# A change to a kernel

A Trainium2 kernel in raw Bass. Each change is traced through the code before it is run; then its result is given, and at the end why.

## The inputs

The reference program's inputs, by name, type and shape:

~~~text
x: float32 [64, 128, 256]
ctx_1024: float32 [64, 128, 256]
mask_BxS2_ik0: int32 [64, 128]
g_xattn: float32 [1]
g_ffn: float32 [1]
L0_xattn_Wq: float32 [256, 256]
L0_xattn_bq: float32 [256]
L0_xattn_Wk: float32 [256, 256]
L0_xattn_bk: float32 [256]
L0_xattn_Wv: float32 [256, 256]
L0_xattn_bv: float32 [256]
L0_ffn_Wg: float32 [8, 256]
L0_ffn_W1: float32 [8, 512, 256]
L0_ffn_W2: float32 [8, 256, 512]
L0_ffn_W3: float32 [8, 512, 256]
~~~

## The kernel

This version passes the check below. Parts that the changes do not touch are left out, as marked.

~~~python
from contextlib import ExitStack
import numpy as np
import concourse.bass as bass
from concourse import mybir
F32 = mybir.dt.float32
BF16 = mybir.dt.bfloat16
FP16 = mybir.dt.float16
F32R = mybir.dt.float32r
I32 = mybir.dt.int32
U32 = mybir.dt.uint32
ALU = mybir.AluOpType
ACT = mybir.ActivationFunctionType
AX_X = mybir.AxisListType.X
P = 128
D = 256
HEADS = 16
DH = 16
GB = 4
GT = GB * P
KD = D // P
VW = 32
EPS = 1e-5
# ... lines 23 to 26 left out
ROW = D + E
RG = 32
TILES = HEADS * RG // P
MASK_ROW, MAX_ROW = 1, RG - 1
A_K, B_K = RG - 1, RG
MAGIC = 1597463007.0
Q_SENT, K_SENT = 16 * 4, 16 * 5
LN_OPS = 16
ROUNDS = 10
DVE_CUTS, ACT_CUTS = 3, 3
# ... lines 37 to 42 stand in the diff
OT_AT = 2
R_AT, ST_AT = P, 2 * P
class Batch:
    def __init__(self, k, s, total):
# ... lines 47 to 52 left out
    def times(self, n, more=0):
        return self.k * (8 * n) + (self.s * n + more)
# ... lines 55 to 57 left out
    def tok(self):
# ... lines 59 to 65 left out
class Group:
    def __init__(self, k, p, total):
        self.k, self.p, self.total = k + p // 2, p % 2, total
    def on(self, n):
        return Group(self.k, self.p + n, self.total)
    @property
    def ok(self):
        return 0 <= 2 * self.k + self.p < self.total
    def times(self, n, more=0):
        return self.k * (2 * n) + (self.p * n + more)
    def turn(self, n, more=0):
        return self.k * n + more
    @property
    def tok(self):
        return self.k * (2 * GT) + self.p * GT
    @property
    def tile(self):
        return self.k * (2 * P) + self.p * P
def wait(eng, sem, value):
    if value > 0:
        eng.wait_ge(sem, value)
class Chain:
    def __init__(self, eng, sem, base=0):
        self.eng, self.sem, self.base, self.n = eng, sem, base, 0
    def link(self, ins):
        ins.then_inc(self.sem, 1)
        self.n += 1
        self.eng.wait_ge(self.sem, self.base + self.n)
def attention(nc, ctx, w, x, ctx_t, mask, g_x, wq, bq, wk, bk, wv, bv, wg_t, out, rows, scores_t,
              mask_bias):
    n_tok = x.shape[0]
    NB = n_tok // P
    NG = NB // GB
    def sb(name, shape, dt=F32):
        return ctx.enter_context(nc.sbuf_tensor(name, shape, dt))
    def sem(name):
        return ctx.enter_context(nc.semaphore(name))
    def bank(name, dt=F32):
        return ctx.enter_context(nc.psum_tensor(name, [P, 512], dt))
    ident = w["ident"]
    w_raw = [sb(f"w_raw_{i}", [P, KD, D]) for i in "kqv"]
    w_hi = [sb(f"w_hi_{i}", [P, KD, D], F32R) for i in "kqv"]
    w_lo = [sb(f"w_lo_{i}", [P, KD, D], F32R) for i in "kqv"]
    wg_sb = sb("wg_sb", [P, KD, GB, E])
    bq_sb, bk_sb = sb("bq_sb", [P, KD]), sb("bk_sb", [P, KD])
    bv_sb = sb("bv_sb", [P, D])
    gx_raw, gx = sb("gx_raw", [P, 1]), sb("gx", [P, 1])
    mask_nat = sb("mask_nat", [NB, P], I32)
    bias_nat = sb("bias_nat", [NB, P])
    x_in = [sb(f"x_in{p}", [P, GB, D]) for p in range(2)]
    c_t = sb("c_t", [P, KD, GT])
# ... lines 117 to 122 stand in the diff
    q_val, k_val = sb("q_val", [P, KD, GT]), sb("k_val", [P, KD, GT])
    q_st = [sb(f"q_st{p}", [P, TILES, GT]) for p in range(2)]
    k_st = [sb(f"k_st{p}", [P, TILES, GT]) for p in range(2)]
    v_aug = [sb(f"v_aug{p}", [P, GB, HEADS, VW]) for p in range(2)]
# ... lines 127 to 130 left out
    o_n_last = sb("o_n_last", [P, D])
    rden, rden_g, o_n = sb("rden", [P, HEADS]), sb("rden_g", [P, HEADS]), sb("o_n", [P, D])
    x_res = [sb(f"x_res{p}", [P, GB, D]) for p in range(2)]
    x2 = [sb(f"x2_{p}", [P, GB, D]) for p in range(2)]
    stats2 = sb("stats2", [P, 6])
    mv2 = [sb(f"mv2_{p}", [P, GB, 2]) for p in range(2)]
    v2, y2, t2 = sb("v2", [P, GB]), sb("y2", [P, GB]), sb("t2", [P, GB])
    nm2 = sb("nm2", [P, GB])
    v3, y3, t3, nm3 = sb("v3", [P, GB]), sb("y3", [P, GB]), sb("t3", [P, GB]), sb("nm3", [P, GB])
# ... lines 140 to 149 left out
    a_ps = [bank(f"a_ps{i}") for i in range(2)]
    b_ps = [bank(f"b_ps{i}") for i in range(2)]
    pv_ps = bank("pv_ps")
    f_ps = bank("f_ps")
    m_ps = bank("m_ps")
    o_ps = bank("o_ps")
    s_wq, s_wk, s_wv, s_misc = sem("s_wq"), sem("s_wk"), sem("s_wv"), sem("s_misc")
    s_ones, s_zero, s_rows1 = sem("s_ones"), sem("s_zero"), sem("s_rows1")
    s_bias, s_bias_st, s_gx = sem("s_bias"), sem("s_bias_st"), sem("s_gx")
# ... lines 159 to 162 left out
    s_mv1, s_ln1, s_xn = sem("s_mv1"), sem("s_ln1"), sem("s_xn")
    s_st1 = sem("s_st1")
    f_done = sem("f_done")
    f_free = [sem(f"f_free{i}") for i in range(2)]
    q_done, k_done = sem("q_done"), sem("k_done")
    s_q = [sem(f"s_q{p}") for p in range(2)]
    s_k = [sem(f"s_k{p}") for p in range(2)]
# ... lines 170 to 172 left out
    b_done, exp_done, pv_done, pv_out = sem("b_done"), sem("exp_done"), sem("pv_done"), sem("pv_out")
# ... lines 174 to 178 left out
    s_out = [sem(f"s_out{p}") for p in range(2)]
    s_row, s_scr, rm_done = w["s_row"], w["s_scr"], w["rm_done"]
    s_const, s_turn, s_same_ps, s_same = sem("s_const"), sem("s_turn"), sem("s_same_ps"), sem("s_same")
# ... lines 182 to 187 stand in the diff
    def steps(eng, step):
        for g in range(NG):
            for j in range(GB):
# ... lines 191 to 193 left out
    def group(n):
        return Group(n // 2, n % 2, NG)
    def first(g):
        return 2 * g.k + g.p == 0
    def at_last(b, g, j):
# ... lines 199 to 206 stand in the diff
            def load_const(dst, src, ready):
                sp.dma_start(dst, src).then_inc(ready, 16)
            def square(m):
                return m.rearrange("(k p) n -> p k n", p=P)
            def over_rows(v):
                return v.rearrange("(a n) -> a n", a=1).to_broadcast([P, v.shape[0]])
            def load_x(g):
                if g.ok:
                    wait(sp, s_xn, g.times(4, -4))
                    sp.dma_start(x_in[g.p][:], x[bass.ds(g.tok, GT), :].rearrange("(t p) d -> p t d", p=P)).then_inc(s_x[g.p], 16)
            def load_c(g):
                if g.ok:
                    wait(sp, cl_done, g.times(KD))
                    sp.dma_start(c_t[:], ctx_t[:, bass.ds(g.tok, GT)].rearrange("(k p) t -> p k t", p=P)).then_inc(s_c, 16)
            def load_mask(g):
                if g.ok:
                    wait(sp, f_free[1], g.times(4, -6))
                    sp.dma_start(mask_b[g.p][:], mask.rearrange("b (a s) -> a (b s)", a=1)[:, bass.ds(g.tok, GT)].to_broadcast([P, GT])).then_inc(s_mask[g.p], 16)
            def spread(st, val, m, s):
                return st[0:P:2, 2 * m + s, :], val[s:P:2, m, :]
            def stack_q(g):
                if not g.ok:
                    return
                wait(sp, b_done, g.times(16, -16))
                for m in range(KD):
                    sp.wait_ge(q_done, g.times(2, m + 1))
# ... lines 233 to 249 stand in the diff
                    sp.dma_start(x_res[g.p][:], x[bass.ds(g.tok, GT), :].rearrange("(t p) d -> p t d", p=P)).then_inc(s_res[g.p], 16)
            def max_rows(b):
                if b.ok:
                    sp.wait_ge(neg_done, b.times(1, 1))
                    sp.dma_start(q_st[b.group.p][MAX_ROW:P:RG, :, b.j * P:(b.j + 1) * P], neg_m[b.s % 2][:]).then_inc(s_m[b.s % 2], 16)
            def store_x2(g):
                if g.ok:
                    sp.wait_ge(x2_done, g.times(4, 4))
                    sp.dma_start(out[bass.ds(g.tok, GT), :].rearrange("(t p) d -> p t d", p=P), x2[g.p][:]).then_inc(s_out[g.p], 16)
            def store_rows(g):
                if g.ok:
                    sp.wait_ge(st_out, g.times(1, 1))
# ... lines 262 to 289 stand in the diff
                if b.j == 0:
                    if first(g):
                        load_c(g.on(2))
                        load_x(g.on(2))
                        load_mask(g.on(2))
# ... lines 295 to 298 left out
                if b.j == 2:
                    stack_q(g.on(1))
                    store_rows(g.on(-3))
                    load_x(g.on(3))
                if b.j == 3:
                    load_c(g.on(3))
                    load_mask(g.on(3))
# ... lines 306 to 310 left out
            for p in range(2):
                sp.wait_ge(s_out[p], 16 * (NG // 2))
            sp.wait_ge(s_rows1, 16 * 2)
# ... lines 314 to 326 stand in the diff
                for _ in range(3):
                    c.link(pool.tensor_tensor(t[:], y[:], y[:], ALU.mult))
                    c.link(pool.tensor_tensor(t[:], t[:], v[:], ALU.mult))
                    c.link(pool.tensor_scalar(t[:], t[:], -0.5, 1.5, ALU.mult, ALU.add))
                    c.link(pool.tensor_tensor(y[:], y[:], t[:], ALU.mult))
            def scales(c, mv, v, y, t, nm):
                rsqrt(c, mv[:, :, 1], v, y, t)
                c.link(pool.tensor_tensor(t[:], mv[:, :, 0], y[:], ALU.mult))
                c.link(pool.tensor_scalar(nm[:], t[:], -1.0, None, ALU.mult))
                assert c.n == LN_OPS
            def ln1(g):
# ... lines 338 to 344 stand in the diff
                    wait(pool, xn2_done, g.times(4))
                    scales(Chain(pool, ln2, g.times(LN_OPS)), mv2[g.p], v2, y2, t2, nm2)
            def context_lo(g):
                if g.ok:
                    wait(pool, f_done, g.times(8, -8))
# ... lines 350 to 352 left out
            def add_rows(b):
                if b.ok:
# ... lines 355 to 360 left out
                    pool.tensor_tensor(x2[g.p][:, b.j, :], o_n[:], x_res[g.p][:, b.j, :], ALU.add).then_inc(x2_done, 1)
            def search_consts():
                c = Chain(pool, s_turn)
# ... lines 364 to 367 left out
                                          pattern=[[E, GB]], channel_multiplier=-1))
                for i in range(CUTS):
                    pool.memset(nth[:, i:i + 1], i + 1.0).then_inc(s_const, 1)
# ... lines 371 to 378 stand in the diff
                add_rows(b.back(4))
                if b.j == 1:
                    ln1(g.on(2))
# ... lines 382 to 385 left out
                if at_last(b, 0, 0):
# ... lines 387 to 389 left out
            ln2_scales(group(NG - 2))
            add_rows(batch(NB - 3))
            add_rows(batch(NB - 2))
# ... lines 393 to 399 stand in the diff
                    act.activation(xn_hi[:, k, :], f_bank(g, k)[:], ACT.Copy).then_inc(xh_done, 1)
            def weights_hi(i, ready):
                act.wait_ge(ready, 32)
                act.activation(w_hi[i][:], w_raw[i][:], ACT.Copy).then_inc(wh_done, 1)
            def context_hi(g):
                if g.ok:
                    act.wait_ge(s_c, g.times(16, 16))
                    wait(act, f_done, g.times(8, -8))
                    for k in range(KD):
                        act.activation(c_hi[g.p][:, k, :], c_t[:, k, :], ACT.Copy).then_inc(ch_done, 1)
            def q_out(g, m):
                if g.ok:
                    f_wait(g, 4 + m)
# ... lines 413 to 424 stand in the diff
                        act.activation(xn[:, t, :], x_in[g.p][:, t, :], ACT.Identity, bias=nm1[:, t:t + 1],
                                       scale=y1[:, t:t + 1]).then_inc(s_xn, 1)
            def exp(b, q, ps=b_ps):
                if b.ok:
                    act.wait_ge(b_done, b.times(4, q + 1))
# ... lines 430 to 432 left out
                    act.activation(p_t[b.s % 2][:, 4 * r:4 * r + 4, :], ps[q % 2][:].rearrange("p (h s) -> p h s", s=P),
                                   ACT.Exp, scale=SCALE).then_inc(exp_done, 1)
            def negate(b):
                if b.ok:
                    act.wait_ge(mt_done, b.times(1, 1))
                    wait(act, s_m[b.s % 2], b.turn(2, 16))
                    act.activation(neg_m[b.s % 2][:], m_ps[0:HEADS, 0:P], ACT.Copy, scale=-1.0).then_inc(neg_done, 1)
            def pv_copy(b, ps=pv_ps):
                if b.ok:
                    act.wait_ge(pv_done, b.times(1, 1))
                    wait(act, ot_done, b.times(1, -1))
                    act.activation(o_t[b.s % 2][:], ps[:].rearrange("p (a s) -> p a s", s=P), ACT.Copy).then_inc(pv_out, 1)
            def normalise2(g, ts):
                if g.ok:
                    act.wait_ge(ln2, g.times(LN_OPS, LN_OPS))
                    wait(act, s_row[g.p], g.turn(16))
                    for t in ts:
                        act.activation(row[g.p][:, t, 0:D], x2[g.p][:, t, :], ACT.Identity, bias=nm2[:, t:t + 1],
                                       scale=y2[:, t:t + 1]).then_inc(xn2_done, 1)
            def xt2_copy(g, k, ps=pv_ps):
                if g.ok:
                    act.wait_ge(xt2_done, g.times(2, k + 1))
                    wait(act, r_done, g.times(1))
                    act.activation(xn2_t[:, k, :], ps[:], ACT.Copy).then_inc(xt2_out, 1)
            def router_out(g):
# ... lines 458 to 477 stand in the diff
                    xt2_copy(g.on(-3), b.j)
                exp(b.back(2), 0)
                negate(b.back(1))
                exp(b.back(2), 1)
                if b.j == 0:
                    if first(g):
# ... lines 484 to 497 left out
                    q_out(f, 0)
                    normalise2(g.on(-2), (0, 1))
                if b.j == 2:
# ... lines 501 to 506 stand in the diff
                for t in ts:
                    act.activation(row[1][:, t, 0:D], x2[1][:, t, :], ACT.Identity, bias=nm3[:, t:t + 1],
                                   scale=y3[:, t:t + 1]).then_inc(n_act, 1)
            def last_turned():
                act.wait_ge(xt_last, 1)
                act.wait_ge(r_done, NG - 1)
                act.activation(xn2_t[:, 0, :], pv_ps[:], ACT.Copy).then_inc(xo_act, 1)
# ... lines 514 to 516 left out
            xt2_copy(group(NG - 3), 1, f_ps)
# ... lines 518 to 521 left out
            for q in range(4):
                exp(batch(NB - 1), q, b_ps if q < 2 else a_ps)
            pv_copy(batch(NB - 2))
            pv_copy(batch(NB - 1), f_ps)
            normalise2(group(NG - 2), range(GB))
            xt2_copy(group(NG - 2), 0, b_ps[1])
            xt2_copy(group(NG - 2), 1, a_ps[1])
            last_rows((0, 2))
            router_out(group(NG - 2))
            last_turned()
            router_out(group(NG - 1))
            act.wait_ge(s_const, CUTS)
# ... lines 534 to 546 stand in the diff
                for t in ts:
                    dve.bn_aggr(mv1[:, t, :], stats1[:, t, :]).then_inc(s_mv1, 1)
            def weights_rest(i):
                dve.wait_ge(wh_done, i + 1)
                dve.tensor_tensor(w_lo[i][:], w_raw[i][:], w_hi[i][:].bitcast(F32), ALU.subtract).then_inc(wl_done, 1)
            def xn_rest(g, k):
                if g.ok:
                    dve.wait_ge(xh_done, g.times(2, k + 1))
# ... lines 555 to 568 stand in the diff
                    dve.wait_ge(f_done, g.times(8, 7 + i))
                    if i == 0:
# ... lines 571 to 577 stand in the diff
                if b.ok:
                    dve.wait_ge(a_done, b.times(4, q + 1))
                    if q == 0:
                        wait(dve, mt_done, b.times(1, -1))
                    dve.tensor_reduce(m_sb[b.s % 2][:, 4 * q:4 * q + 4], a_ps[q % 2][:].rearrange("p (h s) -> p h s", s=P),
                                      AX_X, ALU.max).then_inc(max_done, 1)
            def row_scores(g):
                if g.ok:
                    dve.wait_ge(st_done, g.times(1, 1))
                    dve.tensor_copy(row[g.p][:, :, D:ROW],
                                    m_ps[:, ST_AT:ST_AT + P].rearrange("p (t e) -> p t e", e=VW)[:, :, 0:E]).then_inc(st_out, 1)
# ... lines 589 to 594 left out
            def again():
                dve.wait_ge(w["s_id"], 2)
                dve.tensor_copy(expert_of[:].rearrange("p (n e) -> p n e", e=E),
                                ident[0:E, 0:E].unsqueeze(1).to_broadcast([E, CHUNKS, E])).then_inc(s_again, 1)
                dve.tensor_copy(row_of[:].rearrange("p (n e) -> p n e", e=VW),
                                ident[0:VW, 0:VW].unsqueeze(1).to_broadcast([VW, GB, VW])).then_inc(s_again, 1)
            def of_turns():
                dve.wait_ge(s_same_ps, 1)
                dve.tensor_copy(turn[:], m_ps[:, R_AT + P:R_AT + P + GB]).then_inc(s_same, 1)
                dve.tensor_copy(same[:], m_ps[:, R_AT:R_AT + P]).then_inc(s_same, 1)
                dve.tensor_scalar(same_act[:], m_ps[:, R_AT:R_AT + P], -0.5, 0.0, ALU.mult, ALU.add).then_inc(s_same, 1)
                dve.tensor_scalar(off_expert[:], m_ps[:, R_AT:R_AT + P], 1.0, BIG, ALU.subtract, ALU.mult).then_inc(s_same, 1)
            folds = [0]
            def fold(v0, v1, u):
# ... lines 609 to 611 left out
                if u == 0:
                    dve.tensor_scalar(to, by_turn[:, v0:v1, 0, :], turn[:, 0:1], 0.0, ALU.mult, ALU.add).then_inc(s_fold, 1)
                else:
                    dve.scalar_tensor_tensor(out=to, in0=by_turn[:, v0:v1, u, :], scalar=turn[:, u:u + 1], in1=to,
                                             op0=ALU.mult, op1=ALU.add).then_inc(s_fold, 1)
# ... lines 617 to 626 left out
            def first_cuts():
                c = Chain(dve, s_bound, 2)
                dve.tensor_scalar(low[0][:], own_ends[:, 1:2], -1.0, None, ALU.mult).then_inc(s_low, 1)
# ... lines 630 to 634 left out
                dve.tensor_scalar(cuts[:, 0:CUTS], nth[:], steps_[:, 0:1], low[0][:, 0:1], ALU.mult, ALU.add).then_inc(s_cut, 1)
                dve.tensor_copy(cuts[:, SLOTS - 1:SLOTS], low[0][:]).then_inc(s_top, 1)
            def divide(b, ps=o_ps):
# ... lines 638 to 642 left out
                dve.reciprocal(rden[:], o[:, :, DH]).then_inc(rd_done, 1)
            def scale_out(b, ps=o_ps, to=o_n):
# ... lines 645 to 647 left out
                dve.tensor_scalar(rden_g[:], rden[:], gx[:, 0:1], None, ALU.mult).then_inc(rg_done, 1)
# ... lines 649 to 651 left out
                o = ps[:].rearrange("p (h v) -> p h v", v=VW)
                dve.tensor_tensor(to[:].rearrange("p (h d) -> p h d", d=DH), o[:, :, 0:DH],
                                  rden_g[:].unsqueeze(2).to_broadcast([P, HEADS, DH]), ALU.mult).then_inc(ot_out, 1)
            def row_stats(b):
                if not b.ok:
                    return
                g = b.group
                dve.wait_ge(x2_done, b.times(1, 1))
                wait(dve, mv2_done, b.times(1))
                dve.bn_stats(stats2[:], x2[g.p][:, b.j, :]).then_inc(st2_done, 1)
# ... lines 662 to 688 stand in the diff
                    if first(b.group):
                        xn_rest(f, 0)
                    xn_rest(f, 1)
# ... lines 692 to 714 left out
                if at_last(b, 0, 1):
                    of_turns()
                for u in range(GB):
                    if at_last(b, NG - 1, u):
# ... lines 719 to 721 left out
            def add_last():
                b = batch(NB - 1)
                dve.wait_ge(ot_out, NB)
                dve.wait_ge(s_res[1], b.group.turn(16, 16))
# ... lines 726 to 741 stand in the diff
                    dve.tensor_scalar(row[1][:, t, 0:D], x2[1][:, t, :], y3[:, t:t + 1], nm3[:, t:t + 1], ALU.mult,
                                      ALU.add).then_inc(n_dve, 1)
            def last_turned():
                dve.wait_ge(xt_last, 2)
                dve.wait_ge(r_done, NG - 1)
                dve.tensor_copy(xn2_t[:, 1, :], o_ps[:]).then_inc(xo_dve, 1)
# ... lines 748 to 765 left out
            divide(batch(NB - 1), b_ps[0])
            scale_out(batch(NB - 1), b_ps[0], o_n_last)
# ... lines 768 to 773 left out
            last_turned()
            fold_last(2)
            first_cuts()
# ... lines 777 to 790 stand in the diff
                else:
                    pe.wait_ge(f_free[1 - i], g.times(4, (u - 1) // 2 + 1))
                if u < 2:
                    pe.wait_ge(s_xn, g.times(4, 4))
                    for t in range(GB):
                        mm = pe.transpose(ps[:, t * P:(t + 1) * P], xn[:, t, u * P:(u + 1) * P], ident[:])
                elif u < 6:
                    w_, hi, lo = (0, c_hi[g.p], c_lo[g.p]) if u < 4 else (1, xn_hi, xn_lo)
                    if first(g):
                        pe.wait_ge(wl_done, w_ + 1)
# ... lines 801 to 808 stand in the diff
                        mm = pe.matmul(ps[:], a[w_][:, k, cols], x_[:, k, :], start=(n == 0), stop=(n == len(passes_) - 1))
                else:
                    if first(g):
                        pe.wait_ge(wl_done, 3)
                    for t in range(2):
                        tok = slice((2 * (u - 6) + t) * P, (2 * (u - 6) + t + 1) * P)
                        passes_ = [(x_[g.p], a, k) for x_, a in ((c_hi, w_hi), (c_hi, w_lo), (c_lo, w_hi)) for k in range(KD)]
                        for n, (x_, a, k) in enumerate(passes_):
                            mm = pe.matmul(ps[:, t * D:(t + 1) * D], x_[:, k, tok], a[2][:, k, :], start=(n == 0), stop=(n == len(passes_) - 1))
                mm.then_inc(f_done, 1)
            def scores(b, x):
                back = b.back(2)
                if b.ok:
                    g = b.group
                    if x == 0 and b.j == 0:
                        pe.wait_ge(s_q[g.p], g.turn(Q_SENT, Q_SENT))
                        pe.wait_ge(s_k[g.p], g.turn(K_SENT, K_SENT))
# ... lines 826 to 830 left out
                for t in range(TILES):
                    for i in range(2):
                        if b.ok:
                            r, tok = RG * (2 * x + i), slice(b.j * P, (b.j + 1) * P)
# ... lines 835 to 839 left out
                    for i in range(2):
                        if back.ok:
                            r, tok = RG * (2 * (1 - x) + i), slice(back.j * P, (back.j + 1) * P)
# ... lines 843 to 845 left out
                            if t == TILES - 1:
                                mm.then_inc(b_done, 1)
            def values(b, q, back, ps=pv_ps):
                if not b.ok:
                    return
                if q == 0:
                    if b.j in (1, 2) and back.ok:
                        pe.wait_ge(xt2_out, back.times(2, b.j))
                    pe.wait_ge(f_free[1], b.group.times(4, 4))
                    pe.wait_ge(f_free[0], b.group.times(4, 4))
# ... lines 856 to 880 left out
            def scores_back(g, b):
                if g.ok:
                    pe.wait_ge(r_out, g.times(1, 1))
                    m_free(b)
                    pe.transpose(m_ps[:, ST_AT:ST_AT + P], scores_of(g), ident[:]).then_inc(st_done, 1)
            def turns(b):
                pe.wait_ge(s_turn, 3)
                pe.wait_ge(s_again, 2)
                pe.wait_ge(f_free[1], 4)
                m_free(b)
                pe.matmul(m_ps[:, R_AT:R_AT + P], expert_of[:], expert_of[:], start=True, stop=True)
                pe.matmul(m_ps[:, R_AT + P:R_AT + P + GB], row_of[:], in_turn[:], start=True, stop=True).then_inc(s_same_ps, 1)
# ... lines 893 to 897 left out
            def max_t(b):
                use, g = b.back(1), b.group.on(-3)
                if use.ok:
                    if use.k + use.s == 0:
                        pe.wait_ge(f_free[1], 4)
# ... lines 903 to 908 left out
                    pe.transpose(m_ps[0:HEADS, 0:P], m_sb[use.s % 2][:], ident[:]).then_inc(mt_done, 1)
# ... lines 910 to 927 left out
            def last_scores(b, x):
# ... lines 929 to 932 left out
                ps, p, tok = (b_ps, a_ps)[x], b.group.p, slice(b.j * P, (b.j + 1) * P)
                for t in range(TILES):
                    for i in range(2):
# ... lines 936 to 938 left out
                        if t == TILES - 1:
                            mm.then_inc(b_done, 1)
            def last_back():
                pe.wait_ge(pv_out, NB - 1)
                pe.wait_ge(ot_out, NB - 1)
                for t in range(GB):
                    pe.wait_ge((n_act, n_dve)[t % 2], t // 2 + 1)
                    for k, ps in enumerate((pv_ps, o_ps)):
                        mm = pe.transpose(ps[:, t * P:(t + 1) * P], row[1][:, t, k * P:(k + 1) * P], ident[:])
                        if t == GB - 1:
                            mm.then_inc(xt_last, 1)
            def last_router():
                pe.wait_ge(r_out, NG - 1)
                for k in range(KD):
                    pe.wait_ge((xo_act, xo_dve)[k], 1)
                    for t in range(GB):
# ... lines 955 to 967 stand in the diff
                    front(g.on(1), 0)
                front(g.on(1), 2 * b.j + 1)
                for q in range(4):
# ... lines 971 to 987 left out
            pe.wait_ge(f_free[0], 4 * NG)
            pe.wait_ge(f_free[1], 4 * NG)
# ... lines 990 to 1017 left out
def choose_and_run(nc, ctx, w, rows, scores_t, g_f, w1_t, w3_t, w2_t, out):
# ... lines 1019 to 1024 left out
    NG = n_tok // GT
# ... lines 1026 to 1031 left out
    def sb(name, shape, dt=F32):
        return ctx.enter_context(nc.sbuf_tensor(name, shape, dt))
    def sem(name):
        return ctx.enter_context(nc.semaphore(name))
# ... lines 1036 to 1056 left out
    before, tile_diff, from_last = sb("before", [TP, TP], FP16), sb("tile_diff", [TP, TP], FP16), sb("from_last", [TP, TP], FP16)
# ... lines 1058 to 1102 left out
    s_xg = [[sem(f"s_xg{p}_{h}") for h in range(HT)] for p in range(2)]
# ... lines 1104 to 1110 left out
    def sync(sp):
# ... lines 1112 to 1119 left out
        sp.dma_start(gf_raw[:], g_f.rearrange("(a n) -> a n", a=1).to_broadcast([P, 1])).then_inc(s_g, 16)
# ... lines 1121 to 1135 left out
    def gpsimd(pool):
# ... lines 1137 to 1150 left out
        c.link(pool.affine_select(out=less_half[:, 0:T], in_=less_half[:, 0:T], compare_op=ALU.is_ge, fill=0.0,
                                  base=T - 1, pattern=[[0, T]], channel_multiplier=-1))
        c.link(pool.affine_select(out=less_half[:, T:TP], in_=less_half[:, T:TP], compare_op=ALU.is_ge, fill=0.0,
                                  base=-T, pattern=[[0, T]], channel_multiplier=1))
        c.link(pool.affine_select(out=less_before[:], in_=less_half[:], compare_op=ALU.is_ge, fill=0.0, base=-1,
                                  pattern=[[1, TP]], channel_multiplier=-1))
        c.link(pool.tensor_scalar(before[:], less_before[:], -1.0, 0.0, ALU.mult, ALU.add))
        c.link(pool.memset(from_last[:], 0.0))
        c.link(pool.affine_select(out=from_last[:], in_=from_last[:], compare_op=ALU.not_equal, fill=1.0, base=1,
                                  pattern=[[-1, TP]], channel_multiplier=1))
        c.link(pool.memset(from_last[:, T:T + 1], 0.0))
        c.link(pool.memset(tile_diff[:], 0.0))
        c.link(pool.affine_select(out=tile_diff[:], in_=tile_diff[:], compare_op=ALU.not_equal, fill=1.0, base=0,
                                  pattern=[[-1, TP]], channel_multiplier=1))
# ... lines 1165 to 1173 left out
        def gather(e, halves):
# ... lines 1175 to 1181 left out
            for h in halves:
                pool.wait_ge(s_idx, HT * e + h + 1)
                for st in range(h * TT, (h + 1) * TT):
                    pool.indirect_dma_start(xg[e % 2][:, st, :], None, rows[:, :],
                                            bass.IndirectOffsetOnAxis(ap=idx[e % 2][:, st:st + 1], axis=0)).then_inc(s_xg[e % 2][h], 16)
        def add(e):
# ... lines 1188 to 1190 left out
            for st in range(ST):
                pool.wait_ge(y_out, ST * e + st + 1)
                pool.indirect_dma_start(out[:, :], bass.IndirectOffsetOnAxis(ap=idx_add[e % 2][:, st:st + 1], axis=0),
                                        y[st][:], None, compute_op=ALU.add).then_inc(s_add[st], 16)
# ... lines 1195 to 1201 left out
    def scalar(act):
# ... lines 1203 to 1211 left out
        def weights_hi(e, i):
            if e < E:
                act.wait_ge(s_w[e % 2], 48 * (e // 2) + 48)
                if i < 2:
                    wait(act, h3_done, HID * (e - 1))
                else:
                    wait(act, y_done, ST * (e - 1))
                act.activation(w_hi[e % 2][i][:], raw_w[e % 2][i][:], ACT.Copy).then_inc(w_hi_done, 1)
# ... lines 1220 to 1225 left out
        def weigh(e):
            if e < E:
                act.wait_ge(s_raw, e + 1)
                wait(act, s_wt, e)
                act.activation(e_s[:], raw_s[:], ACT.Exp, bias=neg_top[:, e:e + 1], accum_out=sum_s[:]).then_inc(s_es, 1)
# ... lines 1231 to 1239 left out
        def y_copy(e, st):
# ... lines 1241 to 1243 left out
            act.activation(y[st][:], y_ps[st % 2][:, 0:D], ACT.Copy, scale=weight[e % 2][:, st:st + 1]).then_inc(y_out, 1)
# ... lines 1245 to 1249 left out
        act.activation(gf[:], gf_raw[:], ACT.Tanh).then_inc(s_gf, 1)
# ... lines 1251 to 1271 left out
    def vector(dve):
# ... lines 1273 to 1278 left out
        def top(r):
# ... lines 1280 to 1286 left out
            if r == 2:
                dve.wait_ge(s_top, 3)
                dve.tensor_scalar(neg_top[:], top_all[:], -1.0, None, ALU.mult).then_inc(s_top, 1)
# ... lines 1290 to 1294 left out
        def next_base(r):
            if r == ROUNDS - 1:
                return
            if r > 0:
                dve.scalar_tensor_tensor(out=low[r % 2][:], in0=passes[:, r - 1:r], scalar=steps[:, r - 1:r], in1=low[1 - r % 2][:],
                                         op0=ALU.mult, op1=ALU.add).then_inc(s_low, 1)
                dve.wait_ge(s_low, r + 1)
            dve.tensor_scalar(base[:], nth[:], steps[:, r + 1:r + 2], low[r % 2][:, 0:1], ALU.mult, ALU.add).then_inc(s_base, 1)
        def decide(r):
# ... lines 1304 to 1307 left out
            if r < ROUNDS - 1:
                dve.wait_ge(s_base, r + 1)
                dve.scalar_tensor_tensor(out=cuts[:, CUTS * (r + 1):CUTS * (r + 2)], in0=steps[:, r:r + 1].to_broadcast([P, CUTS]),
                                         scalar=passes[:, r:r + 1], in1=base[:], op0=ALU.mult, op1=ALU.add).then_inc(s_cut, 1)
# ... lines 1312 to 1613 left out
    with nc.Block() as block:
        @block.sync
        def _(sp):
            sync(sp)
        @block.gpsimd
        def _(pool):
            gpsimd(pool)
        @block.scalar
        def _(act):
            scalar(act)
        @block.vector
        def _(dve):
            vector(dve)
        @block.tensor
        def _(pe):
            tensor(pe)
def build(nc, x, ctx_t, mask, g_x, g_f, wq, bq, wk, bk, wv, bv, wg_t, w1_t, w3_t, w2_t, out):
# ... lines 1631 to 1633 left out
    mask_bias = nc.dram_tensor("mask_scratch", (1, n_tok), F32, kind="Internal").ap()
    with ExitStack() as whole:
        w = {"ident": whole.enter_context(nc.sbuf_tensor("ident", [P, P], F32)),
             "sc": whole.enter_context(nc.sbuf_tensor("sc", [P, n_tok // CHUNKS], F32)),
             "rm": whole.enter_context(nc.sbuf_tensor("rm", [P, 2, n_tok // GT], F32)),
             "nth": whole.enter_context(nc.sbuf_tensor("nth", [P, CUTS], F32)),
             "powers": whole.enter_context(nc.sbuf_tensor("powers", [P, ROUNDS], F32)),
             "steps": whole.enter_context(nc.sbuf_tensor("steps", [P, ROUNDS], F32)),
             "cuts": whole.enter_context(nc.sbuf_tensor("cuts", [P, SLOTS], F32)),
             "low": [whole.enter_context(nc.sbuf_tensor(f"low{i}", [P, 1], F32)) for i in range(2)],
             "ends": whole.enter_context(nc.sbuf_tensor("ends", [P, 2], F32)),
             "same": whole.enter_context(nc.sbuf_tensor("same", [P, P], FP16)),
             "same_act": whole.enter_context(nc.sbuf_tensor("same_act", [P, P], FP16)),
             "xg": [whole.enter_context(nc.sbuf_tensor(f"xg{p}", [P, n_tok // E // P, ROW], F32)) for p in range(2)],
             "s_id": whole.enter_context(nc.semaphore("s_id")),
             "s_ends": whole.enter_context(nc.semaphore("s_ends")),
             "s_cut": whole.enter_context(nc.semaphore("s_cut")),
             "s_low": whole.enter_context(nc.semaphore("s_low")),
             "s_top": whole.enter_context(nc.semaphore("s_top")),
             "s_sign": whole.enter_context(nc.semaphore("s_sign")),
             "s_scr": whole.enter_context(nc.semaphore("s_scr")),
             "s_row": [whole.enter_context(nc.semaphore(f"s_row{p}")) for p in range(2)],
             "rm_done": whole.enter_context(nc.semaphore("rm_done")),
# ... lines 1657 to 1700 left out
~~~

## The check

Each version is built for the chip and then run in the instruction-level simulator with its race detector on. The run must end, and the outputs must be finite and agree with the reference within bounds. A version can fail by a data race, a semaphore race, a deadlock, NaN or inf, wrong values, a read of memory that it has not written, or a refusal by the build. The simulator fills memory that was never written with NaN and refuses most reads of bytes that still belong to an earlier tile.

## Change 1, to the kernel above

~~~diff
--- before.py
+++ after.py
@@ -37,6 +37,7 @@
 CUTS = DVE_CUTS + ACT_CUTS
 SLOTS = CUTS * ROUNDS + 2
 SEEN = 14
+WARM = 20
 LAST_OPS = 12
 CHUNKS = P // E
 BIG = 1e30
@@ -117,6 +118,7 @@
     c_hi = [sb(f"c_hi{p}", [P, KD, GT], F32R) for p in range(2)]
     c_lo = [sb(f"c_lo{p}", [P, KD, GT], F32R) for p in range(2)]
     mask_b = [sb(f"mask_b{p}", [P, GT], I32) for p in range(2)]
+    warm = sb("warm", [P, 512], BF16)
     stats1, mv1 = sb("stats1", [P, GB, 6]), sb("mv1", [P, GB, 2])
     v1, y1, t1, nm1 = sb("v1", [P, GB]), sb("y1", [P, GB]), sb("t1", [P, GB]), sb("nm1", [P, GB])
     xn, xn_hi, xn_lo = sb("xn", [P, GB, D]), sb("xn_hi", [P, KD, GT], F32R), sb("xn_lo", [P, KD, GT], F32R)
@@ -182,6 +184,7 @@
     s_fold, s_ends, s_bcast, s_bound, s_low = sem("s_fold"), w["s_ends"], sem("s_bcast"), sem("s_bound"), w["s_low"]
     s_cut, s_top = w["s_cut"], w["s_top"]
     s_again, rg_done = sem("s_again"), sem("rg_done")
+    s_warm, s_ln0, s_vones = sem("s_warm"), sem("s_ln0"), sem("s_vones")
     ln2_last, n_act, n_dve = sem("ln2_last"), sem("n_act"), sem("n_dve")
     xt_last, xo_act, xo_dve = sem("xt_last"), sem("xo_act"), sem("xo_dve")
     expert_of, row_of = sb("expert_of", [E, P]), sb("row_of", [VW, P])
@@ -199,8 +202,12 @@
         return 2 * b.group.k + b.group.p == g and b.j == j
     def scores_of(g):
         return scores_all[:, bass.ds(g.tile, P)]
-    def f_bank(g, i):
-        return m_ps if i == 1 and first(g) else f_ps
+    def f_bank(g, u):
+        if first(g):
+            return (f_ps, m_ps, a_ps[0], a_ps[1], b_ps[0], b_ps[1], pv_ps, o_ps)[u]
+        return f_ps
+    def f_place(g, u):
+        return (2, 3, 0, 1, 4, 5, 6, 7)[u] if first(g) else u
     with nc.Block() as block:
         @block.sync
         def _(sp):
@@ -233,17 +240,20 @@
                     for s in range(2):
                         to, from_ = spread(q_st[g.p], q_val, m, s)
                         sp.dma_start(to, from_).then_inc(s_q[g.p], 16)
+            def mask_row(g):
+                wait(sp, b_done, g.times(16, -16))
+                sp.dma_start(k_st[g.p][MASK_ROW:P:RG, :, :],
+                             mask_bias[0:1, bass.ds(g.tok, GT)].unsqueeze(1).to_broadcast([P // RG, TILES, GT])).then_inc(s_k[g.p], 16)
             def stack_k(g):
                 if not g.ok:
                     return
-                wait(sp, b_done, g.times(16, -16))
+                if not first(g):
+                    mask_row(g)
                 for m in range(KD):
                     sp.wait_ge(k_done, g.times(2, m + 1))
                     for s in range(2):
                         to, from_ = spread(k_st[g.p], k_val, m, s)
                         sp.dma_start(to, from_).then_inc(s_k[g.p], 16)
-                sp.dma_start(k_st[g.p][MASK_ROW:P:RG, :, :],
-                             mask_bias[0:1, bass.ds(g.tok, GT)].unsqueeze(1).to_broadcast([P // RG, TILES, GT])).then_inc(s_k[g.p], 16)
             def residual(g):
                 if g.ok:
                     wait(sp, x2_done, g.times(4, -4))
@@ -262,28 +272,23 @@
                     sp.dma_start(rows[bass.ds(g.tok, GT), :].rearrange("(t p) d -> p t d", p=P), row[g.p]).then_inc(s_row[g.p], 16)
             load_x(Group(0, 0, NG))
             load_c(Group(0, 0, NG))
+            load_const(mask_nat[:], mask, s_misc)
+            load_x(Group(0, 1, NG))
             load_mask(Group(0, 0, NG))
-            load_const(w_raw[0][:], square(wk), s_wk)
-            load_const(bk_sb[:], bk, s_wk)
-            load_const(mask_nat[:], mask, s_misc)
-            load_const(w_raw[1][:], square(wq), s_wq)
-            load_const(bq_sb[:], bq, s_wq)
-            load_const(w_raw[2][:], square(wv), s_wv)
-            load_const(bv_sb[:], over_rows(bv), s_wv)
-            load_x(Group(0, 1, NG))
-            sp.wait_ge(s_bias, 1)
-            sp.dma_start(mask_bias.rearrange("a (b s) -> (a b) s", s=P), bias_nat[:]).then_inc(s_bias_st, 16)
-            sp.wait_ge(s_bias_st, 16)
             sp.wait_ge(s_ones, 4)
             for p in range(2):
                 load_const(k_st[p][MAX_ROW:P:RG, :, :], q_st[p][MAX_ROW:P:RG, :, :], s_rows1)
+            sp.wait_ge(s_bias, 1)
+            sp.dma_start(mask_bias.rearrange("a (b s) -> (a b) s", s=P), bias_nat[:]).then_inc(s_bias_st, 16)
+            load_c(Group(0, 1, NG))
+            sp.wait_ge(s_bias_st, 16)
+            mask_row(Group(0, 0, NG))
             stack_k(Group(0, 0, NG))
+            stack_q(Group(0, 0, NG))
+            load_mask(Group(0, 1, NG))
+            load_const(gx_raw[:], over_rows(g_x), s_misc)
             for u in range(GB):
                 load_const(wg_sb[:, :, u, :], square(wg_t), s_misc)
-            load_const(gx_raw[:], over_rows(g_x), s_misc)
-            load_c(Group(0, 1, NG))
-            load_mask(Group(0, 1, NG))
-            stack_q(Group(0, 0, NG))
             def step(sp, b):
                 g = b.group
                 max_rows(b.back(1))
@@ -314,13 +319,12 @@
         @block.gpsimd
         def _(pool):
             for p in range(2):
-                pool.memset(v_aug[p][:], 0.0).then_inc(s_zero, 1)
-            for p in range(2):
                 pool.memset(k_st[p][:], 0.0).then_inc(s_ones, 1)
             pool.memset(ident[:], 0.0).then_inc(w["s_id"], 1)
             pool.wait_ge(w["s_id"], 1)
             pool.affine_select(out=ident[:], in_=ident[:], compare_op=ALU.not_equal, fill=1.0, base=0,
                                pattern=[[-1, P]], channel_multiplier=1).then_inc(w["s_id"], 1)
+            pool.memset(v_aug[0][:], 0.0).then_inc(s_zero, 1)
             def rsqrt(c, var, v, y, t):
                 c.link(pool.tensor_scalar(v[:], var, EPS, None, ALU.add))
                 c.link(pool.tensor_scalar(y[:].bitcast(I32), v[:].bitcast(I32), -0.5, MAGIC, ALU.mult, ALU.add))
@@ -338,7 +342,7 @@
                 if g.ok:
                     pool.wait_ge(s_mv1, g.times(4, 4))
                     wait(pool, s_xn, g.times(4))
-                    scales(Chain(pool, s_ln1, g.times(LN_OPS)), mv1, v1, y1, t1, nm1)
+                    scales(Chain(pool, s_ln1, g.times(LN_OPS, -LN_OPS)), mv1, v1, y1, t1, nm1)
             def ln2_scales(g):
                 if g.ok:
                     pool.wait_ge(mv2_done, g.times(4, 4))
@@ -371,8 +375,8 @@
                 for r in range(ROUNDS):
                     pool.memset(powers[:, r:r + 1], (1.0 + 2.0 ** -20) / float(CUTS + 1) ** (r + 1)).then_inc(s_const, 1)
             context_lo(Group(0, 0, NG))
-            ln1(Group(0, 0, NG))
             ln1(Group(0, 1, NG))
+            pool.memset(v_aug[1][:], 0.0).then_inc(s_zero, 1)
             context_lo(Group(0, 1, NG))
             def step(pool, b):
                 g = b.group
@@ -393,7 +397,7 @@
         @block.scalar
         def _(act):
             def f_wait(g, u):
-                act.wait_ge(f_done, g.times(8, u + 1))
+                act.wait_ge(f_done, g.times(8, f_place(g, u) + 1))
             def xn_t_out(g, k):
                 if g.ok:
                     f_wait(g, k)
@@ -413,12 +417,15 @@
                     if m == 0:
                         last = g.on(-1)
                         wait(act, s_q[last.p], last.turn(Q_SENT, Q_SENT))
-                    act.activation(q_val[:, m, :], f_bank(g, m)[:], ACT.Identity, bias=bq_sb[:, m:m + 1]).then_inc(f_free[m], 1)
+                    act.activation(q_val[:, m, :], f_bank(g, 4 + m)[:], ACT.Identity, bias=bq_sb[:, m:m + 1]).then_inc(f_free[m], 1)
                     act.wait_ge(f_free[m], g.times(4, 3))
                     act.sem_inc(q_done, 1)
             def normalise(g, ts):
                 if g.ok:
-                    act.wait_ge(s_ln1, g.times(LN_OPS, LN_OPS))
+                    if first(g):
+                        act.wait_ge(s_ln0, LAST_OPS)
+                    else:
+                        act.wait_ge(s_ln1, g.times(LN_OPS))
                     wait(act, f_done, g.times(8, -6))
                     act.wait_ge(s_x[g.p], g.turn(16, 16))
                     for t in ts:
@@ -458,20 +465,24 @@
                 if g.ok:
                     act.wait_ge(r_done, g.times(1, 1))
                     act.activation(scores_of(g), m_ps[:, R_AT:R_AT + P], ACT.Copy).then_inc(r_out, 1)
+            def load_weights(i, m, bias, v):
+                act.dma_start(w_raw[i][:], m.rearrange("(k p) n -> p k n", p=P)).then_inc((s_wk, s_wq, s_wv)[i], 16)
+                act.dma_start(bias[:], v).then_inc((s_wk, s_wq, s_wv)[i], 16)
+            load_weights(0, wk, bk_sb, bk)
+            load_weights(1, wq, bq_sb, bq)
+            load_weights(2, wv, bv_sb, bv.rearrange("(a n) -> a n", a=1).to_broadcast([P, D]))
             g = Group(0, 0, NG)
             context_hi(g)
             weights_hi(0, s_wk)
+            weights_hi(1, s_wq)
             normalise(g, range(GB))
-            weights_hi(1, s_wq)
             weights_hi(2, s_wv)
             for k in range(KD):
                 xn_t_out(g, k)
+            normalise(Group(0, 1, NG), range(GB))
             for m in range(KD):
                 q_out(g, m)
-            normalise(Group(0, 1, NG), range(GB))
             context_hi(Group(0, 1, NG))
-            act.wait_ge(s_misc, 16 * 6)
-            act.activation(gx[:], gx_raw[:], ACT.Tanh).then_inc(s_gx, 1)
             def step(act, b):
                 g, f = b.group, b.group.on(1)
                 if b.j < 2:
@@ -501,6 +512,9 @@
                     normalise(g.on(2), range(GB))
                 if b.j == 3:
                     xn_t_out(g.on(2), 0)
+                if at_last(b, 0, 2):
+                    act.wait_ge(s_misc, 16 * 6)
+                    act.activation(gx[:], gx_raw[:], ACT.Tanh).then_inc(s_gx, 1)
             def last_rows(ts):
                 act.wait_ge(ln2_last, LAST_OPS)
                 act.wait_ge(s_row[1], group(NG - 1).turn(16))
@@ -534,13 +548,14 @@
             act.activation(sign_junk[:], nth[:], ACT.Sign).then_inc(w["s_sign"], 1)
         @block.vector
         def _(dve):
+            dve.memset(warm[:], 0.0).then_inc(s_warm, 1)
             for p in range(2):
                 dve.memset(q_st[p][:], 1.0).then_inc(s_ones, 1)
             def stats(g, ts):
                 if not g.ok:
                     return
                 dve.wait_ge(s_x[g.p], g.turn(16, 16))
-                wait(dve, s_ln1, g.times(LN_OPS))
+                wait(dve, s_ln1, g.times(LN_OPS, -LN_OPS))
                 for t in ts:
                     dve.bn_stats(stats1[:, t, :], x_in[g.p][:, t, :]).then_inc(s_st1, 1)
                 dve.wait_ge(s_st1, g.times(4, ts[-1] + 1))
@@ -555,14 +570,14 @@
                     dve.tensor_tensor(xn_lo[:, k, :], f_bank(g, k)[:], xn_hi[:, k, :].bitcast(F32), ALU.subtract).then_inc(f_free[k], 1)
             def make_k(g, m):
                 if g.ok:
-                    dve.wait_ge(f_done, g.times(8, 3 + m))
+                    dve.wait_ge(f_done, g.times(8, f_place(g, 2 + m) + 1))
                     dve.wait_ge(s_mask[g.p], g.turn(16, 16))
                     if m == 0:
                         last = g.on(-1)
                         wait(dve, s_k[last.p], last.turn(K_SENT, K_SENT))
-                    dve.scalar_tensor_tensor(out=k_val[:, m, :], in0=f_bank(g, m)[:], scalar=bk_sb[:, m:m + 1],
+                    dve.scalar_tensor_tensor(out=k_val[:, m, :], in0=f_bank(g, 2 + m)[:], scalar=bk_sb[:, m:m + 1],
                                              in1=mask_b[g.p][:], op0=ALU.add, op1=ALU.mult).then_inc(f_free[m], 1)
-                    dve.wait_ge(f_free[m], g.times(4, 2))
+                    dve.wait_ge(f_free[m], g.times(4, 1 if first(g) else 2))
                     dve.sem_inc(k_done, 1)
             def make_v(g, i):
                 if g.ok:
@@ -571,7 +586,7 @@
                         wait(dve, pv_done, g.times(4, -4))
                     for t in range(2):
                         ins = dve.tensor_tensor(v_aug[g.p][:, 2 * i + t, :, 0:DH],
-                                                f_bank(g, i)[:, t * D:(t + 1) * D].rearrange("p (h d) -> p h d", d=DH),
+                                                f_bank(g, 6 + i)[:, t * D:(t + 1) * D].rearrange("p (h d) -> p h d", d=DH),
                                                 bv_sb[:].rearrange("p (h d) -> p h d", d=DH), ALU.add)
                     ins.then_inc(f_free[i], 1)
             def maximum(b, q):
@@ -662,27 +677,41 @@
                 dve.wait_ge(st2_done, b.times(1, 1))
                 wait(dve, ln2, g.times(LN_OPS, -LN_OPS))
                 dve.bn_aggr(mv2[g.p][:, b.j, :], stats2[:]).then_inc(mv2_done, 1)
+            def scales_of(c, mean, var, v, y, t, nm):
+                c.link(dve.tensor_scalar(v[:], var, EPS, None, ALU.add))
+                c.link(dve.tensor_scalar(y[:].bitcast(I32), v[:].bitcast(I32), -0.5, MAGIC, ALU.mult, ALU.add))
+                for _ in range(3):
+                    c.link(dve.tensor_tensor(t[:], y[:], y[:], ALU.mult))
+                    c.link(dve.scalar_tensor_tensor(out=t[:], in0=t[:], scalar=-0.5, in1=v[:], op0=ALU.mult, op1=ALU.mult))
+                    c.link(dve.scalar_tensor_tensor(out=y[:], in0=t[:], scalar=1.5, in1=y[:], op0=ALU.add, op1=ALU.mult))
+                c.link(dve.scalar_tensor_tensor(out=nm[:], in0=mean, scalar=-1.0, in1=y[:], op0=ALU.mult, op1=ALU.mult))
+                assert c.n == LAST_OPS
+            def v_ones(p):
+                dve.wait_ge(s_zero, p + 1)
+                dve.memset(v_aug[p][:, :, :, DH:DH + 1], 1.0).then_inc(s_vones, 1)
             g = Group(0, 0, NG)
             stats(g, range(GB))
-            dve.wait_ge(s_zero, 2)
-            for p in range(2):
-                dve.memset(v_aug[p][:, :, :, DH:DH + 1], 1.0).then_inc(s_zero, 1)
+            dve.wait_ge(s_mv1, GB)
+            scales_of(Chain(dve, s_ln0), mv1[:, :, 0], mv1[:, :, 1], v1, y1, t1, nm1)
             dve.wait_ge(s_misc, 16)
             dve.tensor_scalar(bias_nat[:], mask_nat[:], -1.0, MASKED, ALU.add, ALU.mult).then_inc(s_bias, 1)
             weights_rest(0)
-            for k in range(KD):
-                xn_rest(g, k)
+            stats(Group(0, 1, NG), range(GB))
             weights_rest(1)
             for m in range(KD):
                 make_k(g, m)
+            for k in range(KD):
+                xn_rest(g, k)
             weights_rest(2)
+            v_ones(0)
             dve.wait_ge(s_wv, 32)
             for i in range(2):
                 make_v(g, i)
-            stats(Group(0, 1, NG), range(GB))
-            dve.wait_ge(s_gx, 1)
+            v_ones(1)
             def step(dve, b):
                 f = b.group.on(1)
+                if at_last(b, 1, 0):
+                    dve.wait_ge(s_gx, 1)
                 maximum(b, 0)
                 maximum(b, 1)
                 if b.j == 0:
@@ -726,16 +755,7 @@
                 dve.tensor_tensor(x2[1][:, b.j, :], o_n_last[:], x_res[1][:, b.j, :], ALU.add).then_inc(x2_done, 1)
             def last_scales():
                 dve.wait_ge(mv2_done, NB)
-                c = Chain(dve, ln2_last)
-                mean, var = mv2[1][:, :, 0], mv2[1][:, :, 1]
-                c.link(dve.tensor_scalar(v3[:], var, EPS, None, ALU.add))
-                c.link(dve.tensor_scalar(y3[:].bitcast(I32), v3[:].bitcast(I32), -0.5, MAGIC, ALU.mult, ALU.add))
-                for _ in range(3):
-                    c.link(dve.tensor_tensor(t3[:], y3[:], y3[:], ALU.mult))
-                    c.link(dve.scalar_tensor_tensor(out=t3[:], in0=t3[:], scalar=-0.5, in1=v3[:], op0=ALU.mult, op1=ALU.mult))
-                    c.link(dve.scalar_tensor_tensor(out=y3[:], in0=t3[:], scalar=1.5, in1=y3[:], op0=ALU.add, op1=ALU.mult))
-                c.link(dve.scalar_tensor_tensor(out=nm3[:], in0=mean, scalar=-1.0, in1=y3[:], op0=ALU.mult, op1=ALU.mult))
-                assert c.n == LAST_OPS
+                scales_of(Chain(dve, ln2_last), mv2[1][:, :, 0], mv2[1][:, :, 1], v3, y3, t3, nm3)
             def last_rows(ts):
                 dve.wait_ge(s_row[1], group(NG - 1).turn(16))
                 for t in ts:
@@ -777,14 +797,13 @@
             fold_last(3)
         @block.tensor
         def _(pe):
-            pe.wait_ge(w["s_id"], 2)
             def front(g, u):
                 if not g.ok:
                     return
                 i = u % 2
-                ps = f_bank(g, i)
+                ps = f_bank(g, u)
                 if first(g):
-                    wait(pe, f_free[i], u // 2)
+                    pass
                 elif u == 0:
                     wait(pe, f_free[0], g.times(4))
                     wait(pe, f_free[1], g.times(4))
@@ -801,8 +820,9 @@
                     if u < 4:
                         pe.wait_ge(cl_done, g.times(KD, KD))
                     else:
-                        pe.wait_ge(f_free[0], g.times(4, 1))
-                        pe.wait_ge(f_free[1], g.times(4, 1))
+                        turned = 2 if first(g) else 1
+                        pe.wait_ge(f_free[0], g.times(4, turned))
+                        pe.wait_ge(f_free[1], g.times(4, turned))
                     cols = slice(i * P, (i + 1) * P)
                     passes_ = [(a, x_, k) for a, x_ in ((w_hi, hi), (w_lo, hi), (w_hi, lo)) for k in range(KD)]
                     for n, (a, x_, k) in enumerate(passes_):
@@ -955,13 +975,21 @@
                         mm = pe.matmul(m_ps[VW * t:VW * (t + 1), R_AT:R_AT + P], wg_sb[:, k, :, :].rearrange("p u e -> p (u e)"), xn2_t[:, k, t * P:(t + 1) * P],
                                        start=(k == 0), stop=(k == KD - 1))
                 mm.then_inc(r_done, 1)
-            for u in range(8):
+            pe.wait_ge(s_warm, 1)
+            for n in range(WARM):
+                pe.matmul(pv_ps[:], warm[:, 0:P], warm[:], start=True, stop=True)
+            for u in (2, 3, 0, 1, 4, 5, 6, 7):
+                if u == 0:
+                    pe.wait_ge(w["s_id"], 2)
                 front(Group(0, 0, NG), u)
             pe.wait_ge(s_rows1, 16 * 2)
-            pe.wait_ge(s_zero, 4)
-            pe.wait_ge(s_misc, 16 * 6)
+            pe.wait_ge(s_vones, 1)
             def step(pe, b):
                 g = b.group
+                if at_last(b, 1, 3):
+                    pe.wait_ge(s_vones, 2)
+                if at_last(b, 3, 0):
+                    pe.wait_ge(s_misc, 16 * 6)
                 scores(b, 0)
                 max_t(b)
                 if b.j == 0 and first(g):
~~~

### Trace

1. Hunks, in order.
- WARM=20.
- `warm` is [P,512] BF16, 1 KiB per partition.
- New semaphores: s_warm, s_ln0, s_vones.
- f_bank gives group 0 eight separate banks, and f_place maps u to its issue place.
- mask_row is split from stack_k (k_st, s_k).
- The SP prologue is reordered (mask_nat, x1, k_st copies, bias, c1, mask_b[1], gx, wg).
- Pool: the v_aug memsets move, and the ln1 chain base drops by LN_OPS.
- ACT: f_wait uses f_place; q_out reads bank 4+m; normalise waits s_ln0 for group 0; the weights load from ACT's queue; gx moves into step (0,2).
- DVE: warm memset; the stats wait shifts; make_k and make_v use new banks; scales_of and v_ones are added; the prologue order changes.
- PE: the f_free wait for group 0 becomes `pass`; `turned`=2; warm matmuls; order 2,3,0,1,4,5,6,7; s_vones and s_misc waits are placed in steps.

2. Warm matmuls. DVE writes `warm` and increments s_warm; PE waits for 1, so the bytes exist. Operands are bf16 [128,128] and [128,512], and the output is one fp32 bank, pv_ps. The next writer of pv_ps is front(0,6) on the same PE, with `start` on its first pass. TensorE matmuls complete in program order, so the leftover sum is not exposed.

3. s_k with mask_row. For group 0, the k_st memset, the copy into rows 31, 63.. and mask_row's rows 1, 33.. are disjoint or follow `sp.wait_ge(s_ones, 4)`; the DRAM source follows s_bias_st 16. The mask row now increments s_k before k_done. Could it feed an older wait on s_k[p]? For group g+2, SP has already passed stack_k(g+1), whose k_done follows DVE's wait on s_k of g. PE's use of g is covered by b_done at 16(g+2)-16. Both earlier waits are past, so full counts of 80 stay unambiguous.

4. s_misc. DVE waits 16 for mask_nat. The other five loads follow `sp.wait_ge(s_bias, 1)`, which DVE raises after that wait. Total 96 equals 16*6. Each weight semaphore receives two DMAs and is waited at 32, its full count.

5. LN1. Group 0: DVE waits s_mv1 at 4, then does 2 + 9 + 1 = 12 links = LAST_OPS, and normalise waits s_ln0 12. Group 1: stats has threshold 16-16=0, but the DVE chain has already finished reading mv1. Pool's ln1(1) waits s_mv1 8 and s_xn 4, so y1 and nm1 of group 0 have been consumed. Its base is 0, ending at 16, which is normalise's threshold. Group 2 stats waits 16. The numbers agree.

6. xn reuse. normalise(1) waits f_done at 8-6=2. With the new order, 2 means only fronts 2 and 3, not the transposes. Does it overwrite xn under them? On ACT, `xn_t_out(g, k)` for k=0,1 comes first, and f_wait uses f_place 2 and 3, thresholds 3 and 4. Both transposes are complete before that write.

7. f_done thresholds for group 0: make_k waits 1, 2; xn_t_out 3, 4; q_out 5, 6; make_v 7, 8. They match PE's order. Banks: a_ps holds K, f_ps/m_ps the transposes, b_ps Q, pv_ps/o_ps V. Later scores wait on full s_q and s_k, which follow the Q and K reads if q_done is truthful; values waits both f_free at 4, and front(1,0) does too.

8. f_free[m] in group 0. The four increments on f_free[0] are make_k(0,0), xn_rest(0,0), q_out(0,0) and make_v(0,0). DVE order makes make_k first and xn_rest second. make_k's wait of 1 is met only by itself. Front 4 needs xn_lo, hence `turned`=2. Could ACT or make_v supply that 2? Both depend on f_done above 4, hence on front 4, so 2 means xn_rest. load_mask(2)'s f_free[1]>=2 likewise implies make_k is done.

9. Third increment: q_out does `act.activation(q_val..., ...).then_inc(f_free[m], 1)`, then `act.wait_ge(f_free[m], g.times(4, 3))`, then `act.sem_inc(q_done, 1)`. The value 3 is meant to prove q_out's own write complete. Formerly `wait(pe, f_free[i], u // 2)` held front 6 until f_free[0] reached 3, so make_v could not run before q_out. That line is now `pass`.

10. Does another line order make_v(0,0) after q_out(0,0)?
- Front 6 waits wl_done 3 (DVE weights_rest(2)) and PE order after fronts 4, 5; it has c_lo from front 2's wait. None depend on q_out.
- make_v waits f_done 7, s_wv, and `wait(dve, pv_done, g.times(4, -4))`, which is negative and skipped.
- DVE before it runs v_ones(0), which waits s_zero 1, from Pool's early memset.
- ACT meanwhile runs `normalise(Group(0, 1, NG), range(GB))` before q_out, held by Pool's 16-link chain and doing four activations.

So f_free[0] can go 2 → 3 by make_v while q_out's activation is still unfinished or unissued. For m=1, make_v(0,1) waits f_done 8 and has the same freedom.

11. Consequence. The wait at 3 can be met by either of two unordered increments, on ACT and DVE. If make_v's arrives first, ACT signals q_done while q_val may still be in the pipeline; stack_q's DMA then reads q_val with nothing ordering it. ACT issue order does not show completion. In groups 1 and up, front 6 waits `f_free[1 - i]` at 4g+(5//2+1)=4g+3 and front 7 waits f_free[0] at 4g+4. Front 6 therefore follows q_out(g,1) and, by ACT order, q_out(g,0); the ambiguity is confined to group 0.

12. Remaining places. v_ones(0) precedes make_v(0) and PE waits s_vones 1; s_vones 2 comes at step (1,3), and gx is produced in ACT's step (0,2) with DVE waiting at (1,0). The exact batch lag of values and scale_out is in lines left out. No cycle is visible: SP's load_c(1) needs only context_lo(0), whose inputs are already issued. The ACT-queue weight DMAs are plain transfers, which ACT may issue.

13. Weighing. Steps 2 to 7 close. Step 10 leaves ACT's wait f_free[m]>=3 in group 0 satisfiable by DVE's make_v in place of q_out. It is an unordered-increment fault on every schedule, whereas the unguarded q_val read appears only on some. The forecast is a semaphore race in the prologue, with a data race on q_val as its possible follower.

Verdict before the run: it fails with a semaphore race (chance of passing: 5 in 100).

### Result

The version failed with a semaphore race.

~~~text
SemaphoreRace: DVE (I-3629) increments semaphore 135:f_free0 from 3 to 4 and is not ordered after Activation (I-1996)'s wait for it >= 3, which can be met by Activation (I-1994) (incremented it to 3) and also by this update: on hardware the wait may pass after either.
~~~

## Trying a fix

Steps 9 to 11 found this fault. I-1994 is `q_out(0,0)`'s increment, I-1996 its wait for 3, and I-3629 `make_v(0,0)`'s increment, loose since `pass`. `make_v` must wait for `q_done`, for both m; that leaves the new PE order intact.

~~~diff
--- before.py
+++ after.py
@@ -583,4 +583,6 @@
                 if g.ok:
                     dve.wait_ge(f_done, g.times(8, 7 + i))
+                    if first(g):
+                        dve.wait_ge(q_done, i + 1)
                     if i == 0:
                         wait(dve, pv_done, g.times(4, -4))
~~~

ACT raises `q_done` only after its wait for `f_free[m]` >= 3, so `make_v(0, i)` now increments after that wait, and 3 can only mean K, the rest of xn, and Q. The new risk is a cycle, but `q_out` needs only `normalise` of group 1, whose statistics DVE issues earlier, and fronts 4 and 5, whose DVE inputs also come earlier. A fault hidden in the omitted batch steps is what remains. Chance of passing: 84 in 100.

The patched version passed the check.

The run confirms that ordering both `make_v` increments of group 0 after `q_done` clears the reported race, and that no cycle arises; the patched version was not run on a chip. The patch cures the fault. It gives up the freedom of DVE to write V before ACT has written Q, while the fronts keep their new order and banks. By the code, holding fronts 6 and 7 for `f_free[i]` at 3 would also mend it, but would order the V matmuls after `q_out` again; this was not run.

## Why change 1 failed

The rule behind the message: a wait that one increment is meant to meet must not also be satisfiable by another increment that is ordered neither after the wait nor after the increments that the wait counted.

Before the change, `wait(pe, f_free[i], u // 2)` held fronts 6 and 7 of group 0 until `f_free[i]` was 3, so `make_v` came after `q_out` for each `m`.

A chip can be harmed. If `make_v` supplies 3 while the activation is in flight, the wait passes, `q_done` rises and `stack_q` may send `q_val` too early. The Trainium skill's PSUM page says a sequencer instruction waits only for dispatch of earlier work, not for its completion.

The trace in hindsight. The forecast of the trace was right. Steps 9 and 10 decided it, and they hold; step 11 rightly confines the fault to group 0. The result confirms the `f_free[0]` case; the `f_free[1]` case follows from the same code but was not reported. The possible early read of `q_val`, named as a follower, is gone in the patched version, because `q_done` can no longer rise on `make_v`'s increment. Step 12 left the batch lag of `values` and `scale_out` open on left-out lines; the patched version's pass shows that no checked fault came of it.

To carry over. When separate buffers let a producer drop its wait on a shared counting semaphore, list every remaining wait on that counter, an engine's wait on its own increment included, and check whether a later incrementer can now arrive first and meet it.
